# Perceiver layer: cross-attention over a long context, self-attention, gated feed-forward

A Trainium2 kernel in raw Bass, and a series of changes to it. Each change is traced through the code, then its result is given.

The kernel projects 14 context blocks of 896 positions to keys and values, stores them in DRAM scratch, and scores each block once with the upper halves of the keys to find row maxima. A second pass loads the keys back into three rotating `stacks` buffers, where three of every four partitions hold key parts and the fourth holds ones. From block 2 on the vector engine splits each loaded row into high and low parts through the `signed` buffers, and the tensor engine then scores the block. Self-attention and a feed-forward with rounded weights follow. The engines run separate streams ordered only by semaphores, and much SBUF is reused between phases: `third`, freed just before `stacks` is allocated, lies under `stacks[:, 0]`.

## The inputs

The reference program's inputs, by name, type and shape:

~~~text
x: float32 [1, 128, 256]
ctx_1024: float32 [1, 12544, 256]
mask_BxSxS2_bf0: bool [1, 128, 12544]
L0_xattn_Wq: float32 [256, 256]
L0_xattn_bq: float32 [256]
L0_xattn_Wk: float32 [256, 256]
L0_xattn_bk: float32 [256]
L0_xattn_Wv: float32 [256, 256]
L0_xattn_bv: float32 [256]
L0_attn_Wqvk: float32 [256, 768]
L0_attn_Wo: float32 [256, 256]
L0_ffn_w_gate: float32 [768, 256]
L0_ffn_w_up: float32 [768, 256]
L0_ffn_w_down: float32 [256, 768]
~~~

## The kernel

This version passes the check below. Parts that the changes do not touch are left out, as marked.

~~~python
import concourse.bass as bass
from concourse import mybir
from contextlib import ExitStack
H = 16
HD = 16
D = H * HD
Q = 128
SK = 12544
F = 768
P = 128
DC = D // P
KT = SK // P
T = 7
NB = KT // T
BK = T * P
HK = BK // 2
HT = H // DC
PR = H // 2
SLOTS = 3
STRIDE = SLOTS + 1
SR = 96
VW = HD + 1
TILE_ROWS = P // 4
PAIR_ROWS = P // 2
MAX_ROWS = (32, 96)
NG = H // 2
PIECES = 4
UP = (6, 8)
GROUPS = [range(g + w * UP[0], g + UP[0] + w * UP[1]) for g in range(0, T * PR, sum(UP)) for w in range(2)]
UNITS = len(GROUPS)
SLOTS_P = 4
BUFS = 3
WHOLE = 2
V_TILES = [range(t, min(t + 2, T)) for t in range(0, T, 2)]
NV = len(V_TILES)
PROJECTIONS = (("k", 0, 0), None, ("v", 0), None, ("k", 0, 1), None, ("v", 1), None,
               ("k", 1, 0), None, ("v", 2), None, ("k", 1, 1), None, ("v", 3), None)
ROOT_GUESS = 1597463007.0
LEAST = -3.0e38
MAGIC = 12582912.0
TILE_PARTS = (slice(0, 1), slice(1, 3), slice(3, 6))
EPS = 1e-5
BIG = -float(2 ** 60)
BLOCK = 32
FT = F // P
FH = F // 2
LAG = NG // 2
PREPARE_SLOT = 9
WARM_FIRST = 9
WARM_OPEN = 2
WARM_FOLD = 23
WARM_PASS = 5
WARM_SELF = (0, 0, 0, 1)
WARM = (14, 10, 7, 8, 9, 13, 6, 2)
def perceiver_layer(nc: bass.Bass, x_d, ctx_d, maskn_d, maskt_d, wqn_d, wqr_d, bqn_d, bqr_d, wk_d, bk_d, wv_d, bv_d,
# ... lines 56 to 58 left out
    ALU, ACT, AX = mybir.AluOpType, mybir.ActivationFunctionType, mybir.AxisListType
    k_d = nc.dram_tensor("k_scratch", [NB, DC, P, BK], f32, kind="Internal").ap()
    k_lo_d = nc.dram_tensor("k_lo_scratch", [WHOLE, DC, P, BK], f32, kind="Internal").ap()
    v_d = nc.dram_tensor("v_scratch", [NB, P, T * H * VW], f32, kind="Internal").ap()
    with ExitStack() as stack_of_contexts:
        enter = stack_of_contexts.enter_context
        def sb(name, shape, dt=f32):
            return enter(nc.sbuf_tensor(name, shape, dt))
        def sem(name):
            return enter(nc.semaphore(name))
# ... lines 69 to 74 left out
        WN = 3 * DC * F
        w_raw = early[:, 0:WN]
        late = early[:, WN:WN + 4096]
        with nc.sbuf_tensor("third", [P, PR * BK], f32) as third_area:
            third = third_area[:, :]
        stacks = sb("stacks", [P, BUFS, PR, BK], f32r)
        k_full = third[:, 0:2 * DC * BK].rearrange("p (b m k) -> p b m k", b=2, m=DC)
        k_upper = third[:, 0:2 * DC * BK].bitcast(bf16).rearrange("p (b m k h) -> p b m k h", b=2, m=DC, h=2)[:, :, :, :, 1]
        ctx_bufs = (ctx_t, third[:, 2 * DC * BK:3 * DC * BK])
        k_lo = third[:, 3 * DC * BK:].rearrange("p (m k) -> p m k", m=DC)
        ctx_parts = stacks[:, 2, :, :].rearrange("p (b c l) k -> p b c l k", b=2, c=2)
        ctx_hi, ctx_lo = ctx_parts[:, :, 0], ctx_parts[:, :, 1]
        middle = sb("middle", [P, 4 * 8 * Q])
        mask_all = middle[:, 0:SK // 4].bitcast(i32)
        probs = [area[:, n * UP[0] * 2 * Q:(UP[0] + n * UP[1]) * 2 * Q] for area in (middle, late) for n in range(2)]
        v_in = sb("v_in", [P, 2 * T * H * VW])
        v_ring = v_in[:, :].rearrange("p (b t h w) -> p b t h w", b=2, t=T, h=H)
        w_kv = v_in[:, 2 * PR * Q:2 * PR * Q + 2 * DC * D]
        q_pair = sb("q_pair", [P, 2, DC, Q], bf16)
        q_stack = sb("q_stack", [P, PR, 2, Q], f32r)
# ... lines 95 to 135 left out
        ps_a = enter(nc.psum_tensor("ps_a", [P, 7, 512], f32))
        ps_k = enter(nc.psum_tensor("ps_k", [P, 512], f32))
        ps_v = ps_a[:, 6, :]
        UNIT_BANK = (0, UP[0] // 2)
# ... lines 140 to 156 left out
        v_back = [sem(f"v_back{i}") for i in range(2)]
        out_stored = sem("out_stored")
        consts_set, row_mask_clear, rows_ready, x3_ready, bias_ready, eye_spread = (
            sem(n) for n in ("consts_set", "row_mask_clear", "rows_ready", "x3_ready", "bias_ready", "eye_spread"))
        ctx_hi_ready, ctx_split, w_split = sem("ctx_hi_ready"), sem("ctx_split"), sem("w_split")
        shared_scored = sem("shared_scored")
        max_copied, run_taken = sem("max_copied"), sem("run_taken")
        k_projected, v_projected, v_evacuated = (sem(n) for n in ("k_projected", "v_projected", "v_evacuated"))
        hi_ready, lo_ready = sem("hi_ready"), sem("lo_ready")
        rounded, stack_split, third_filled = sem("rounded"), sem("stack_split"), sem("third_filled")
        max_scored, max_taken = sem("max_scored"), sem("max_taken")
        row_max_ready, max_rows_ready = sem("row_max_ready"), sem("max_rows_ready")
        first_rows_set, second_rows_set = sem("first_rows_set"), sem("second_rows_set")
        scored, exp_done, prob_slots_free = (sem(n) for n in ("scored", "exp_done", "prob_slots_free"))
        q_ready, q_projected, q_copied, q_spread = sem("q_ready"), sem("q_projected"), sem("q_copied"), sem("q_spread")
        normed, transposed, transposed_copied = sem("normed"), sem("transposed"), sem("transposed_copied")
        flag_asked, flag_summed, flag_ready = sem("flag_asked"), sem("flag_summed"), sem("flag_ready")
        sums_copied, sums_turned = sem("sums_copied"), sem("sums_turned")
        weights_ready = sem("weights_ready")
# ... lines 176 to 184 left out
        up_scale_ready, up_shifted, up_clipped, up_unshifted, both_scales_ready, up_scaled = (
            sem(n) for n in ("up_scale_ready", "up_shifted", "up_clipped", "up_unshifted", "both_scales_ready", "up_scaled"))
        rows_rounded, gate_scale_ready, gate_shifted = sem("rows_rounded"), sem("gate_scale_ready"), sem("gate_shifted")
        last_scale_ready, part_shifted, part_ready, down_done, result_ready = (
            sem(n) for n in ("last_scale_ready", "part_shifted", "part_ready", "down_done", "result_ready"))
        gate_size_ready, signs_taken, signs_ready = sem("gate_size_ready"), sem("signs_taken"), sem("signs_ready")
        dve_steps = sem("dve_steps")
        s_probs_t = middle[:, H * Q:2 * H * Q].rearrange("p (j n q) -> p j n q", j=4, n=4)
        signed = [w[:, :, :, :].rearrange("p a c n -> p (a c n)")[:, 0:BK] for w in (w_hi, w_lo)]
        signed.append(early[:, WN + 4096:WN + 4096 + BK].bitcast(f32r))
        w_blocks = w_raw.rearrange("p (n b) -> p n b", b=BLOCK)
        ffn_wt = w_raw[:, DC * F:].rearrange("p (w c o) -> p w c o", w=2, c=DC)
        eye_4 = down_w[:, 0:STRIDE * P]
        down_wt = down_w[:, :].rearrange("p (t o) -> p t o", t=FT)
        q2_split = late[:, 0:2 * D].rearrange("p (e m q) -> p e m q", e=2, m=DC)
        k2_t = late[:, H * Q:H * Q + DC * Q].rearrange("p (m k) -> p m k", m=DC)
        v2_sb = late[:, 2304:2304 + H * VW].rearrange("p (h w) -> p h w", h=H)
        sums_sb = late[:, 2688:3200]
        up_q, gate_q = late[:, 0:F], late[:, F:2 * F]
# ... lines 204 to 209 left out
        def first_piece(tile, n):
            c, half = n % 2, slice(n // 2 * HK, (n // 2 + 1) * HK)
            return tile[:, c, half]
        def group_heads(u):
            m, e, n = u // 4, u // 2 % 2, u % 2
            rows = ((2, 3), (0, 1)) if n == 0 else ((0, 1), (2, 3))
            return [[(j, m * HT + 2 * j + e) for j in part] for part in rows]
        def copied_rows(u):
            return running[:, 2 * (u ^ 1):2 * (u ^ 1) + 2, :]
        def pair_scores(u, w):
            bank = w * (2 + 2 * (u % 2))
            return ps_a[:, bank:bank + 2, 0:HK]
        def cell(u, k, ab):
            if UP[u % 2] == 8:
                return 2 * ab + k // 4, k % 4
            if ab == 0:
                return (1, k) if k < 2 else (0, k - 2)
            return (2, k) if k < 4 else (1, k - 2)
        def max_rows(ab, part):
            row, a = MAX_ROWS[ab], part * PR // 2
            return (q_stack[row:row + 1, a:a + PR // 2, ab, :],
                    ps_a[row:row + 1, 3 + 2 * part:5 + 2 * part, :].rearrange("p n (a b q) -> p (n a) b q", a=2, b=2)[:, :, ab, :])
        def scored_in(slot):
            u = slot // 2
            return (1, u + LAG) if u < LAG else (0, u - LAG)
        block = enter(nc.Block())
        @block.sync
        def _(sp):
# ... lines 238 to 240 left out
            for n in range(2):
                half = slice(n * HK, (n + 1) * HK)
                sp.dma_start(ctx_t.rearrange("p (c k) -> p c k", c=DC)[:, :, half], ctx_d[0][:, :, half]).then_inc(first_in[n], 16)
            sp.dma_start(w_kv[:, DC * D:], wv_d.rearrange("p c n -> p (c n)")).then_inc(wv_in, 16)
            sp.dma_start(wqn[:], wqn_d).then_inc(wqn_in, 16)
            sp.dma_start(bk[:], bk_d).then_inc(bk_in, 16)
            sp.dma_start(bqn[:], bqn_d).then_inc(bq_in, 16)
            sp.dma_start(head_mask[:], headmask_d).then_inc(masks_in, 16)
# ... lines 249 to 260 left out
            sp.dma_start(wo[:], wo_d).then_inc(attn_w_in, 16)
            def load(s, par):
                sp.wait_ge(ctx_split, (s - 1) * PIECES)
                sp.dma_start(ctx_bufs[par], ctx_d[s]).then_inc(ctx_in[par], 16)
            def store_keys(s, par, m):
                sp.wait_ge(hi_ready, (s * DC + m + 1) * 2)
                sp.dma_start(k_d[s, m], k_full[:, par, m, :]).then_inc(hi_stored[par][m], 16)
                if isinstance(s, int) and s < WHOLE:
                    sp.wait_ge(lo_ready, (s * DC + m + 1) * 2)
                    sp.dma_start(k_lo_d[s, m], k_lo[:, m, :]).then_inc(lo_stored[m], 16)
            def store_values(s, par):
                sp.wait_ge(v_evacuated, s * NV + NV)
                sp.dma_start(v_d[s], v_new[:, par].rearrange("p t h w -> p (t h w)")).then_inc(v_stored[par], 16)
            def move(s, par):
                load(s + 2, par)
                store_keys(s, par, 0)
                store_keys(s, par, 1)
                store_values(s, par)
            for s in range(WHOLE):
# ... lines 280 to 283 left out
            def load_keys(b):
                for m in range(DC):
                    for slot in range(1, STRIDE):
                        src = (k_lo_d if slot == 2 and b < WHOLE else k_d)[b, m]
                        sp.dma_start(stacks[slot::STRIDE, (b + 1) % BUFS, m * PR // 2:(m + 1) * PR // 2, :].bitcast(f32),
                                     src.rearrange("(p r) k -> r p k", r=2 * HD)).then_inc(stack_in[b % BUFS][m], 16)
            def load_values(b):
                sp.dma_start(v_in[:, b % 2 * T * H * VW:(b % 2 + 1) * T * H * VW], v_d[b]).then_inc(v_back[b % 2], 16)
            def wait_keys_stored(b):
                for m in range(DC):
                    sp.wait_ge(hi_stored[b][m], 16)
                    sp.wait_ge(lo_stored[m], 16 * (b + 1))
            wait_keys_stored(0)
            sp.wait_ge(consts_set, 8)
            load_keys(0)
            for par in range(2):
# ... lines 300 to 302 left out
            sp.wait_ge(w_split, 2)
            sp.wait_ge(q_spread, 8)
            sp.wait_ge(v_stored[0], 16)
            load_values(0)
            wait_keys_stored(1)
            sp.wait_ge(consts_set, 9)
            load_keys(1)
            sp.wait_ge(v_stored[1], 16)
            load_values(1)
            sp.wait_ge(third_filled, DC)
            load_keys(2)
            sp.wait_ge(row_max_ready, NB + 1)
            sp.dma_start(w_raw[:, 0:DC * F], wup_d).then_inc(ffn_w_in, 16)
            sp.dma_start(w_raw[:, DC * F:2 * DC * F], wgate_d).then_inc(ffn_w_in, 16)
            sp.dma_start(w_raw[:, 2 * DC * F:], wdown_d).then_inc(ffn_w_in, 16)
            for b in range(2, NB):
                if b + 1 < NB:
                    sp.wait_ge(scored, (b - 1) * UNITS)
                    load_keys(b + 1)
# ... lines 322 to 325 left out
        def _(pool):
# ... lines 327 to 331 left out
            for n, (fill, value) in enumerate(fills[:-2]):
                nc.gpsimd.memset(fill, value).then_inc(consts_set, 1)
                pool.wait_ge(consts_set, n + 1)
            def split_context(s, par, first):
                for n in range(PIECES):
                    pool.wait_ge(ctx_hi_ready, s * PIECES + n + 1)
                    if not first:
                        pool.wait_ge(run_taken, (s - 2) * NG + LAG + 2 * n)
                    c, half = n // 2, slice(n % 2 * HK, (n % 2 + 1) * HK)
                    nc.gpsimd.tensor_tensor(ctx_lo[:, par, c, half], ctx_bufs[par][:, c * BK:(c + 1) * BK][:, half],
                                            ctx_hi[:, par, c, half].bitcast(f32), ALU.subtract).then_inc(ctx_split, 1)
            def load_rows(s, par, first):
                if not first:
                    pool.wait_ge(mask_in[par], (s - par) * 8)
                    pool.wait_ge(max_scored, (s - 1) * NG)
                pool.dma_start(mask_b[:, par, :], maskn_d[s].bitcast(u8)).then_inc(mask_in[par], 16)
            def spread_queries(ab):
                nc.gpsimd.tensor_scalar(q_stack[:, :, ab, :], qr, row_mask[:, ab:ab + 1], 1.0, ALU.mult,
                                        ALU.mult).then_inc(q_spread, 1)
                nc.gpsimd.tensor_scalar(qh, qr, row_mask[:, 2 + ab:3 + ab], 1.0, ALU.mult, ALU.mult).then_inc(q_spread, 1)
                pool.wait_ge(q_spread, 4 * ab + 1)
                nc.gpsimd.tensor_scalar(q_stack[:, :, ab, :], q_stack[:, :, ab, :].bitcast(f32), row_mask[:, 4:5], 1.0,
                                        ALU.mult, ALU.mult).then_inc(q_spread, 1)
                pool.wait_ge(q_spread, 4 * ab + 3)
                nc.gpsimd.tensor_tensor(q_stack[:, :, ab, :], q_stack[:, :, ab, :].bitcast(f32), qh,
                                        ALU.add).then_inc(q_spread, 1)
                pool.wait_ge(q_spread, 4 * ab + 4)
            pool.wait_ge(mask_all_in[1], 16)
            load_rows(0, 0, True)
            load_rows(1, 1, True)
            pool.wait_ge(ctx_split, PIECES)
            split_context(1, 1, True)
            pool.wait_ge(q_copied, 1)
            pool.wait_ge(rows_ready, 1)
            spread_queries(0)
            spread_queries(1)
            split_context(2, 0, False)
            load_rows(2, 0, False)
            for n, (fill, value) in enumerate(fills[-2:]):
                nc.gpsimd.memset(fill, value).then_inc(consts_set, 1)
                pool.wait_ge(consts_set, len(fills) - 1 + n)
            split_context(3, 1, False)
            load_rows(3, 1, False)
            with pool.Fori(2, NB // 2) as i:
                split_context(i * 2, 0, False)
                load_rows(i * 2, 0, False)
                split_context(i * 2 + 1, 1, False)
                load_rows(i * 2 + 1, 1, False)
            pool.wait_ge(v_projected, NB * NV)
            pool.wait_ge(ctx_split, NB * PIECES)
            nc.gpsimd.memset(stacks[:, 2, :, :].bitcast(f32), 1.0).then_inc(consts_set, 1)
            pool.wait_ge(max_scored, NB * NG)
            for b in range(2):
                pool.wait_ge(mask_in[b], NB * 8)
                pool.dma_start(mask_b[:, b, :], maskt_d[b].bitcast(u8)).then_inc(mask_t_in[b], 16)
            with pool.Fori(1, NB // 2) as i:
                for par in range(2):
                    b = i * 2 + par
                    pool.wait_ge(mask_t_in[par], i * 16)
                    pool.wait_ge(scored, (b - 1) * UNITS)
                    pool.dma_start(mask_b[:, par, :], maskt_d[b].bitcast(u8)).then_inc(mask_t_in[par], 16)
        @block.scalar
        def _(act):
            def high_piece(s, par, n):
                c, half = n // 2, slice(n % 2 * HK, (n % 2 + 1) * HK)
                act.wait_ge(ctx_in[par], s * 8 + par * 8)
                nc.scalar.copy(ctx_hi[:, par, c, half], ctx_bufs[par][:, c * BK:(c + 1) * BK][:, half]).then_inc(ctx_hi_ready, 1)
            def root(nth):
                act.wait_ge(variance_ready, nth)
                nc.scalar.activation(small[:, 2:3], stats[:, 9:10], ACT.Sqrt, bias=magic[:, 2:3]).then_inc(root_ready, 1)
            def high_weights(part, arrived):
                act.wait_ge(arrived, 16)
                nc.scalar.copy(w_hi[:, part].rearrange("p c n -> p (c n)"),
                               w_kv[:, part * DC * D:(part + 1) * DC * D]).then_inc(w_high, 1)
            act.wait_ge(consts_set, 6)
            nc.scalar.activation(stats[:, 20:21], magic[:, 0:1], ACT.Sqrt)
            act.wait_ge(eye_in, 16)
            nc.scalar.copy(eye_4.rearrange("p (n s) -> p n s", s=STRIDE),
                           eye[:, :].unsqueeze(2).to_broadcast([P, P, STRIDE])).then_inc(eye_spread, 1)
            root(1)
            nc.scalar.activation(stats[:, 21:22], magic[:, 1:2], ACT.Exp)
# ... lines 413 to 419 left out
            def evacuate_keys(s, par, m, n, first):
                act.wait_ge(k_projected, (s * DC + m) * 2 + n + 1)
                if not first and n == 0:
                    act.wait_ge(hi_stored[par][m], (s - par) * 8)
                keys = k_full[:, par, m, n * HK:(n + 1) * HK]
                nc.scalar.activation(keys.bitcast(f32r) if first else keys, ps_k[:, 0:HK], ACT.Identity,
                                     bias=bk[:, m:m + 1]).then_inc(hi_ready, 1)
            def evacuate_values(s, par, k):
                act.wait_ge(v_projected, s * NV + k + 1)
                tiles = V_TILES[k]
                nc.scalar.copy(v_new[:, par, tiles[0]:tiles[-1] + 1, :, 0:HD],
                               ps_v[:, 0:len(tiles) * D].rearrange("p (t h d) -> p t h d", t=len(tiles), h=H)
                               ).then_inc(v_evacuated, 1)
            def copy_scores(s, u):
                act.wait_ge(max_scored, s * NG + u + 1)
                if isinstance(s, int) and s == 0:
                    nc.scalar.copy(copied_rows(u), pair_scores(u, 0)).then_inc(run_taken, 1)
                else:
                    act.wait_ge(run_taken, s * NG + u - 1)
                    nc.scalar.copy(staged[:, u % 2], pair_scores(u, 0)).then_inc(max_copied, 1)
            def evacuate(s, par, first=False, ahead=2):
                if not (isinstance(s, int) and s < 2):
                    act.wait_ge(max_scored, (s - 1) * NG)
                    act.wait_ge(v_stored[par], (s - par) * 8)
                for slot, work in enumerate(PROJECTIONS):
                    if first and slot == PREPARE_SLOT:
                        act.wait_ge(causal_in, 16)
                        nc.scalar.copy(causal_b[:], causal[:]).then_inc(eyes_set, 1)
                    if slot % 2:
                        continue
                    if work[0] == "v":
                        evacuate_values(s, par, work[1])
                        if first and work[1] == 0:
                            nc.scalar.mul(big_eye[:], eye[:], BIG).then_inc(eyes_set, 1)
                            nc.scalar.copy(eye_b[:], eye[:]).then_inc(eyes_set, 1)
                        if first and work[1] == 1:
                            high_piece(1, 1, 0)
                            high_piece(1, 1, 1)
                            act.wait_ge(q_projected, 2)
                            nc.scalar.copy(qr.rearrange("p a q -> p (a q)"),
                                           ps_a[:, 4:6, :].rearrange("p a n -> p (a n)")).then_inc(q_copied, 1)
                            high_piece(1, 1, 2)
                            high_piece(1, 1, 3)
                    else:
                        evacuate_keys(s, par, work[1], work[2], isinstance(s, int) and s < 2)
                        if first and slot == 0:
                            act.wait_ge(bq_in, 16)
                            nc.scalar.mul(bqs[:], bqn[:], HD ** -0.5).then_inc(bias_ready, 1)
                            act.wait_ge(bias_ready, 1)
                            act.wait_ge(q_projected, 1)
                            for m in range(DC):
                                nc.scalar.activation(x3[:, m * Q:(m + 1) * Q], ps_a[:, 1, m * Q:(m + 1) * Q], ACT.Identity,
                                                     bias=bqs[:, m:m + 1], scale=HD ** -0.5).then_inc(x3_ready, 1)
                    of_last, u = scored_in(slot)
                    if not (of_last and first):
                        copy_scores(s - of_last, u)
                    if not first and ahead > 0 and slot in (2, 6, 10):
                        if slot == 2:
                            act.wait_ge(v_projected, s * NV)
                        high_piece(s + 1, 1 - par, slot // 4 + 1)
                    if ahead > 1 and slot == 14:
                        act.wait_ge(v_projected, s * NV + 3)
                        high_piece(s + 2, par, 0)
            evacuate(0, 0, first=True)
            evacuate(1, 1)
            with act.Fori(1, NB // 2 - 1) as i:
                evacuate(i * 2, 0)
                evacuate(i * 2 + 1, 1)
            evacuate(NB - 2, 0, ahead=1)
            evacuate(NB - 1, 1, ahead=0)
            for u in range(LAG, NG):
                copy_scores(NB - 1, u)
            act.wait_ge(max_scored, NB * NG)
            for m in range(DC):
                for par in range(2):
                    act.wait_ge(hi_stored[par][m], 16 * NB // 2)
                act.wait_ge(lo_stored[m], 16 * WHOLE)
            act.wait_ge(ctx_split, NB * PIECES)
            for m in range(DC):
                nc.scalar.activation(stacks[:, 0, m * PR // 2:(m + 1) * PR // 2, :].rearrange("p a (n k) -> p (a n) k", n=2),
                                     zeros_b[:, 0:HK].unsqueeze(1).to_broadcast([P, PR, HK]), ACT.Identity,
                                     bias=ones_c[:]).then_inc(third_filled, 1)
            act.wait_ge(q_spread, 8)
            for part in range(2):
                act.wait_ge(max_rows_ready, 2 * part + 2)
                nc.scalar.mul(*max_rows(0, part), 1.0).then_inc(first_rows_set, 1)
            for par in range(2):
                act.wait_ge(v_stored[par], 16 * NB // 2)
            with act.Fori(0, NB // 2) as i:
                for u in range(2 * UNITS):
                    n = i * 2 * UNITS + u
# ... lines 511 to 530 left out
            act.wait_ge(transposed, 3)
            nc.scalar.copy(xt[:, :, :].rearrange("p c q -> p (c q)"), ps_k[:, 0:D]).then_inc(transposed_copied, 1)
            act.wait_ge(gate_scale_ready, 1)
            nc.scalar.activation(gate_q[:, FH:F], ps_a[:, 3, 0:FH], ACT.Identity, bias=magic[:, 0:1],
# ... lines 535 to 540 left out
            nc.scalar.activation(up_q.rearrange("p (n f) -> p n f", n=2), ps_a[:, 0:2, 0:FH], ACT.Identity,
                                 bias=magic[:, 0:1], scale=small[:, 13:14]).then_inc(up_shifted, 1)
            act.wait_ge(up_clipped, 1)
            nc.scalar.activation(up_q, up_q, ACT.Identity, bias=magic[:, 1:2]).then_inc(up_unshifted, 1)
            act.wait_ge(up_unshifted, 1)
            act.wait_ge(both_scales_ready, 1)
# ... lines 547 to 556 left out
        def _(dve):
            steps = [0]
            def link(instruction):
                steps[0] += 1
                instruction.then_inc(dve_steps, 1)
                dve.wait_ge(dve_steps, steps[0])
# ... lines 563 to 572 left out
            def copy_turned(nth, psum):
                dve.wait_ge(transposed, nth)
                nc.vector.tensor_copy(xt[:, :, :].rearrange("p c q -> p (c q)"), psum).then_inc(transposed_copied, 1)
# ... lines 576 to 579 left out
            def low_piece(n):
                dve.wait_ge(ctx_hi_ready, n + 1)
                nc.vector.tensor_tensor(first_piece(ctx_lo[:, 0], n), first_piece(ctx_bufs[0].rearrange("p (c k) -> p c k", c=DC), n),
                                        first_piece(ctx_hi[:, 0], n).bitcast(f32), ALU.subtract).then_inc(ctx_split, 1)
            def low_weights(part):
                dve.wait_ge(w_high, part + 1)
                nc.vector.tensor_tensor(w_lo[:, part].rearrange("p c n -> p (c n)"), w_kv[:, part * DC * D:(part + 1) * DC * D],
                                        w_hi[:, part].rearrange("p c n -> p (c n)").bitcast(f32),
                                        ALU.subtract).then_inc(w_split, 1)
            low_piece(0)
            low_piece(1)
            low_weights(0)
            low_weights(1)
            dve.wait_ge(bk_in, 16)
            def low_keys(s, par, m, n):
                half = slice(n * HK, (n + 1) * HK)
                dve.wait_ge(hi_ready, (s * DC + m) * 2 + n + 1)
                if n == 0 and not (isinstance(s, int) and s == 0):
                    dve.wait_ge(lo_stored[m], s * 16)
                nc.vector.scalar_tensor_tensor(k_lo[:, m, half].bitcast(f32r), ps_k[:, 0:HK], bk[:, m:m + 1],
                                               k_full[:, par, m, half], ALU.add,
                                               ALU.subtract).then_inc(lo_ready, 1)
            low_keys(0, 0, 0, 0)
            low_piece(2)
            low_piece(3)
            dve.wait_ge(masks_in, 16)
            link(nc.vector.tensor_reduce(parity_mask[:], head_mask[:, :].rearrange("p (j e) -> p e j", e=2), AX.X, ALU.max))
            dve.wait_ge(x3_ready, DC)
            nc.vector.tensor_tensor(q_pair[:, :, :, :].rearrange("p e m q -> p e (m q)"),
                                    x3[:, :].unsqueeze(1).to_broadcast([P, 2, D]),
                                    parity_mask[:, :].unsqueeze(2).to_broadcast([P, 2, D]), ALU.mult).then_inc(q_ready, 1)
            nc.vector.memset(row_max, LEAST).then_inc(row_max_ready, 1)
            def ask_flag(n):
                dve.wait_ge(mask_all_in[n], 16)
                nc.vector.tensor_reduce(flag_f[:, n:n + 1], mask_all[:, n * SK // 8:(n + 1) * SK // 8], AX.X,
                                        ALU.max).then_inc(flag_asked, 1)
# ... lines 616 to 624 left out
            def maximum(s, par, u):
                known = isinstance(s, int)
                dve.wait_ge(max_scored, s * NG + u + 1)
                nc.vector.tensor_reduce(block_max[:, 2 * u:2 * u + 2, par], pair_scores(u, 1), AX.X, ALU.max).then_inc(max_taken, 1)
                if not (known and s == 0):
                    if u % LAG == 0:
                        dve.wait_ge(run_taken, (s - 1) * NG + LAG + u)
                    dve.wait_ge(max_copied, (s - 1) * NG + u + 1)
                    nc.vector.tensor_tensor(copied_rows(u), copied_rows(u), staged[:, u % 2], ALU.max).then_inc(run_taken, 1)
            def fold_block_maxima(s, par):
                dve.wait_ge(max_taken, s * NG + NG)
                dve.wait_ge(row_max_ready, s + 1)
                nc.vector.tensor_tensor(row_max, row_max, block_max[:, :, par], ALU.max).then_inc(row_max_ready, 1)
# ... lines 638 to 651 left out
            for u in range(LAG, NG):
                maximum(NB - 1, 1, u)
            dve.wait_ge(run_taken, NB * NG)
            dve.wait_ge(max_taken, NB * NG)
            dve.wait_ge(row_max_ready, NB)
            width = HK // 2
# ... lines 658 to 662 left out
            nc.vector.tensor_reduce(neg_max[:], block_max[:, :, :], AX.X, ALU.max,
                                    negate=True).then_inc(row_max_ready, 1)
            dve.wait_ge(q_spread, 8)
            for part in range(2):
                dve.wait_ge(max_rows_ready, 2 * part + 2)
                nc.vector.tensor_scalar(*max_rows(1, part), 1.0, None, ALU.mult).then_inc(second_rows_set, 1)
            link(nc.vector.tensor_reduce(slot_is[:], eye[:, :].rearrange("p (r s) -> p s r", s=STRIDE), AX.X, ALU.add))
            link(nc.vector.tensor_scalar(hi_sign[:], slot_is[:, 2:3], -2.0, 1.0, ALU.mult, ALU.add))
            link(nc.vector.tensor_tensor(hi_sign[:], hi_sign[:], slot_is[:, 0:1], ALU.subtract))
            for par in range(2):
                dve.wait_ge(v_stored[par], 16 * NB // 2)
            def arrived(b, m):
                dve.wait_ge(stack_in[b % BUFS][m], b // BUFS * 48 + 48)
            def round_row(b, a):
                if a % (PR // 2) == 0:
                    arrived(b, a // (PR // 2))
                if (b - WHOLE) * PR + a >= len(signed):
                    dve.wait_ge(stack_split, (b - WHOLE + 1) * PR + a - len(signed) + 1)
                nc.vector.tensor_scalar(signed[((b - WHOLE) * PR + a) % len(signed)], stacks[:, (b + 1) % BUFS, a, :].bitcast(f32), hi_sign[:], slot_is[:, 0:1],
                                        ALU.mult, ALU.add).then_inc(rounded, 1)
            def split_stack(b):
                round_row(b, 0)
                for a in range(PR):
                    if a + 1 < PR:
                        round_row(b, a + 1)
                    dve.wait_ge(rounded, (b - WHOLE) * PR + a + 1)
                    row = stacks[:, (b + 1) % BUFS, a, :]
                    nc.vector.scalar_tensor_tensor(row, row.bitcast(f32), slot_is[:, 2:3], signed[((b - WHOLE) * PR + a) % len(signed)].bitcast(f32), ALU.mult,
                                                   ALU.add).then_inc(stack_split, 1)
            scale_b = w_scale[:, :].unsqueeze(2).to_broadcast([P, WN // BLOCK, BLOCK])
            rec_b = w_rec[:, :].unsqueeze(2).to_broadcast([P, WN // BLOCK, BLOCK])
            for m in range(DC):
                arrived(1, m)
            nc.vector.memset(peak[:], 0.0).then_inc(stack_split, PR)
            split_stack(2)
            dve.wait_ge(ffn_w_in, 48)
            link(nc.vector.tensor_reduce(w_scale[:], w_blocks, AX.X, ALU.max, apply_absolute_value=True))
            split_stack(3)
            link(nc.vector.tensor_scalar(w_scale[:], w_scale[:], 1.0 / 7.0, 1e-12, ALU.mult, ALU.max))
            link(nc.vector.reciprocal(w_rec[:], w_scale[:]))
            split_stack(4)
            link(nc.vector.tensor_tensor(w_blocks, w_blocks, rec_b, ALU.mult))
            split_stack(5)
            split_stack(6)
            link(nc.vector.tensor_scalar(w_raw, w_raw, MAGIC, MAGIC, ALU.add, ALU.subtract))
            split_stack(7)
            split_stack(8)
            link(nc.vector.tensor_scalar(w_raw, w_raw, 7.0, -8.0, ALU.min, ALU.max))
            split_stack(9)
            split_stack(10)
            link(nc.vector.tensor_tensor(w_blocks, w_blocks, scale_b, ALU.mult))
            for b in range(11, NB):
                split_stack(b)
            link(nc.vector.transpose(down_w[:], w_raw[:, 2 * DC * F:]))
            link(nc.vector.transpose(w_raw[:, 2 * DC * F:], w_raw[:, DC * F:2 * DC * F]))
            nc.vector.transpose(w_raw[:, DC * F:2 * DC * F], w_raw[:, 0:DC * F]).then_inc(weights_ready, 1)
            dve.wait_ge(bv_in, 16)
            link(nc.vector.tensor_tensor(x1[:], x0[:], bv[:], ALU.add))
            dve.wait_ge(prob_slots_free, NB * UNITS + SLOTS_P)
            for half in range(2):
                nc.vector.tensor_copy(sums_sb[:, half * D:(half + 1) * D], attended[:, half * D:(half + 1) * D]
                                      ).then_inc(sums_copied, 1)
# ... lines 725 to 734 left out
            nc.vector.tensor_tensor(q2_split.rearrange("p e m q -> p e (m q)"),
                                    ps_a[:, 4, 0:D].unsqueeze(1).to_broadcast([P, 2, D]),
                                    parity_mask[:, :].unsqueeze(2).to_broadcast([P, 2, D]), ALU.mult).then_inc(q2_copied, 1)
            for j in range(4):
                dve.wait_ge(self_scored, 1)
                nc.vector.tensor_reduce(self_max[:, 4 * j:4 * j + 4], ps_a[:, j, :].rearrange("p (n k) -> p n k", n=4),
                                        AX.X, ALU.max, negate=True).then_inc(self_max_ready, 1)
            for half in range(2):
                dve.wait_ge(self_attended, half + 1)
                nc.vector.tensor_copy(sums_sb[:, half * D:(half + 1) * D], ps_a[:, half, half * D:(half + 1) * D]
                                      ).then_inc(self_copied, 1)
# ... lines 746 to 754 left out
            dve.wait_ge(wv_turned, 1)
            nc.vector.tensor_copy(xt[:, :, :].rearrange("p c q -> p (c q)"), ps_k[:, 0:D]).then_inc(wv_copied, 1)
            dve.wait_ge(wo_done, 1)
            link(nc.vector.tensor_tensor(x2[:], ps_x[:, 0:D], x1[:], ALU.add))
            def ask_peak(views):
                for n, view in enumerate(views):
                    last = nc.vector.tensor_reduce(peak[:, n:n + 1], view, AX.X, ALU.max, apply_absolute_value=True)
                last.then_inc(peak_ready, 1)
            def scales(nth, count, at):
                dve.wait_ge(peak_spread, nth)
                link(nc.vector.tensor_reduce(small[:, at:at + 1], ps_x[:, 0:count * P], AX.X, ALU.max))
                link(nc.vector.tensor_scalar(small[:, at:at + 1], small[:, at:at + 1], 1.0 / 32767.0, 1e-12,
                                             ALU.mult, ALU.max))
                return nc.vector.reciprocal(small[:, at + 1:at + 2], small[:, at:at + 1])
            def shift_up(dst, src, at):
                return nc.vector.tensor_scalar(dst, src, small[:, at + 1:at + 2], MAGIC, ALU.mult, ALU.add)
            def limit(dst):
                return nc.vector.tensor_scalar(dst, dst, MAGIC + 32767.0, MAGIC - 32768.0, ALU.min, ALU.max)
# ... lines 773 to 779 left out
            link(limit(turned_rows))
            nc.vector.tensor_scalar(turned_rows, turned_rows, MAGIC, small[:, 8:9], ALU.subtract, ALU.mult).then_inc(rows_rounded, 1)
            up_ps, gate_ps = ps_a[:, 0:2, 0:FH], ps_a[:, 2:4, 0:FH]
            for n in range(2):
# ... lines 784 to 790 left out
            link(limit(gate_q))
            nc.vector.tensor_scalar(gate_q, gate_q, MAGIC, small[:, 8:9], ALU.subtract, ALU.mult).then_inc(gate_ready, 1)
            dve.wait_ge(ffn_projected, 4)
            ask_peak([up_ps[:, n, :] for n in range(2)])
# ... lines 795 to 798 left out
            dve.wait_ge(gate_size_ready, 1)
            nc.vector.tensor_tensor_reduce(hidden, sig, gate_size, 1.0, 0.0, ALU.mult, ALU.max, peak[:, 0:1]).then_inc(peak_ready, 1)
            dve.wait_ge(up_shifted, 1)
            limit(up_q).then_inc(up_clipped, 1)
            link(scales(4, 1, 8))
            nc.vector.tensor_scalar(small[:, 14:15], small[:, 8:9], small[:, 12:13], None, ALU.mult).then_inc(both_scales_ready, 1)
            link(shift_up(hidden, hidden, 8))
            link(nc.vector.tensor_scalar(hidden, hidden, MAGIC + 32767.0, MAGIC, ALU.min, ALU.subtract))
# ... lines 807 to 884 left out
            def keep_clock(bank, count):
                for _ in range(count):
                    nc.tensor.matmul(bank, zeros_b[:, 0:P], zeros_b[:], start=True, stop=True)
# ... lines 888 to 926 left out
                def slots(s, par, which):
                    for slot in which:
                        project(s, par, slot)
                        of_last, u = scored_in(slot)
                        score_for_max(s - of_last, (1 - par) if of_last else par, u, masked)
                def step(s, par):
                    pe.wait_ge(ctx_split, (s + 1) * PIECES)
                    slots(s, par, range(0, H, 2))
# ... lines 935 to 991 left out
                def arrive(b, j):
                    pe.wait_ge(stack_split, b * PR)
                    if masked:
                        pe.wait_ge(mask_t_in[j % 2], (b - j % 2) * 8 + 16)
# ... lines 996 to 1028 left out
                def turn_rows(nth):
                    pe.wait_ge(normed, nth)
                    for c in range(DC):
                        last = nc.tensor.transpose(ps_k[:, c * Q:(c + 1) * Q], xn[:, c * P:(c + 1) * P], eye[:])
                    last.then_inc(transposed, 1)
# ... lines 1034 to 1040 left out
                def project_rows(out, at):
                    for c in range(DC):
                        last = nc.tensor.matmul(out, wqvk[:, c, at:at + P], xt[:, c, :], start=(c == 0), stop=(c == DC - 1))
                    return last
# ... lines 1045 to 1063 left out
                def causal_terms(js):
                    for j in js:
                        nc.tensor.matmul(flipped_banks[j], causal_b[:], big_eye[:].unsqueeze(1).to_broadcast([P, 4, Q]),
                                         start=True, stop=False, skip_group_check=True)
# ... lines 1068 to 1074 left out
                def lower(j):
                    pe.wait_ge(self_max_ready, j + 1)
                    for n in range(4):
                        at = 4 * j + n
                        last = nc.tensor.matmul(flipped_banks[j][:, n * Q:(n + 1) * Q], self_max[:, at:at + 1].to_broadcast([P, P]),
                                                eye_b[:], start=False, stop=True, skip_group_check=True)
                    last.then_inc(self_lowered, 1)
# ... lines 1082 to 1109 left out
                def spread_peaks(nth, count):
                    pe.wait_ge(peak_ready, nth)
                    for n in range(count):
                        last = nc.tensor.matmul(ps_x[:, n * P:(n + 1) * P], peak[:, n:n + 1].to_broadcast([P, P]), eye[:],
                                                start=True, stop=True)
                    last.then_inc(peak_spread, 1)
# ... lines 1116 to 1147 left out
def kernel(x, ctx_1024, mask_BxSxS2_bf0, L0_xattn_Wq, L0_xattn_bq, L0_xattn_Wk, L0_xattn_bk, L0_xattn_Wv, L0_xattn_bv,
# ... lines 1149 to 1152 left out
    def chunks(w):
        return np.ascontiguousarray(np.asarray(w).reshape(-1, P, np.asarray(w).shape[1]).transpose(1, 0, 2))
    def squares(w):
        n_out, n_in = np.asarray(w).shape
        w = np.asarray(w).reshape(n_out // 32, 32, n_in // P, P // 32, 32)
        return w.transpose(3, 1, 2, 0, 4).reshape(P, n_in // P * n_out)
    def words(a):
        return np.ascontiguousarray(a).view(np.int32)
# ... lines 1161 to 1188 left out
    for name, a in arrays.items():
        a = np.ascontiguousarray(a)
        inputs[f"in_{name}"] = a
        args.append(nc.dram_tensor(f"in_{name}", a.shape, mybir.dt.from_np(a.dtype), kind="ExternalInput").ap())
    out = nc.dram_tensor("out", (Q, D), mybir.dt.float32, kind="ExternalOutput").ap()
# ... lines 1194 to 1197 left out
~~~

## The check

Each version is built for the chip and then run in the instruction-level simulator with its race detector on. The run must end, and the outputs must be finite and agree with the reference within bounds. A version can fail by a data race (a PSUM bank conflict among them), a semaphore race, a deadlock, NaN or inf, wrong values, a read of memory that it has not written, or a refusal by the build. The simulator fills memory that was never written with NaN and refuses most reads of bytes that still belong to an earlier tile.

## Change 1, to the kernel above

~~~diff
--- before.py
+++ after.py
@@ -163,7 +163,7 @@
         max_copied, run_taken = sem("max_copied"), sem("run_taken")
         k_projected, v_projected, v_evacuated = (sem(n) for n in ("k_projected", "v_projected", "v_evacuated"))
         hi_ready, lo_ready = sem("hi_ready"), sem("lo_ready")
-        rounded, stack_split, third_filled = sem("rounded"), sem("stack_split"), sem("third_filled")
+        rounded, stack_split = sem("rounded"), sem("stack_split")
         max_scored, max_taken = sem("max_scored"), sem("max_taken")
         row_max_ready, max_rows_ready = sem("row_max_ready"), sem("max_rows_ready")
         first_rows_set, second_rows_set = sem("first_rows_set"), sem("second_rows_set")
@@ -191,7 +191,6 @@
         dve_steps = sem("dve_steps")
         s_probs_t = middle[:, H * Q:2 * H * Q].rearrange("p (j n q) -> p j n q", j=4, n=4)
         signed = [w[:, :, :, :].rearrange("p a c n -> p (a c n)")[:, 0:BK] for w in (w_hi, w_lo)]
-        signed.append(early[:, WN + 4096:WN + 4096 + BK].bitcast(f32r))
         w_blocks = w_raw.rearrange("p (n b) -> p n b", b=BLOCK)
         ffn_wt = w_raw[:, DC * F:].rearrange("p (w c o) -> p w c o", w=2, c=DC)
         eye_4 = down_w[:, 0:STRIDE * P]
@@ -309,7 +308,7 @@
             load_keys(1)
             sp.wait_ge(v_stored[1], 16)
             load_values(1)
-            sp.wait_ge(third_filled, DC)
+            sp.wait_ge(consts_set, 10)
             load_keys(2)
             sp.wait_ge(row_max_ready, NB + 1)
             sp.dma_start(w_raw[:, 0:DC * F], wup_d).then_inc(ffn_w_in, 16)
@@ -381,6 +380,12 @@
             pool.wait_ge(ctx_split, NB * PIECES)
             nc.gpsimd.memset(stacks[:, 2, :, :].bitcast(f32), 1.0).then_inc(consts_set, 1)
             pool.wait_ge(max_scored, NB * NG)
+            for par in range(2):
+                for m in range(DC):
+                    pool.wait_ge(hi_stored[par][m], 16 * NB // 2)
+            for m in range(DC):
+                pool.wait_ge(lo_stored[m], 16 * WHOLE)
+            nc.gpsimd.memset(stacks[:, 0, :, :].bitcast(f32), 1.0).then_inc(consts_set, 1)
             for b in range(2):
                 pool.wait_ge(mask_in[b], NB * 8)
                 pool.dma_start(mask_b[:, b, :], maskt_d[b].bitcast(u8)).then_inc(mask_t_in[b], 16)
@@ -489,16 +494,6 @@
             evacuate(NB - 1, 1, ahead=0)
             for u in range(LAG, NG):
                 copy_scores(NB - 1, u)
-            act.wait_ge(max_scored, NB * NG)
-            for m in range(DC):
-                for par in range(2):
-                    act.wait_ge(hi_stored[par][m], 16 * NB // 2)
-                act.wait_ge(lo_stored[m], 16 * WHOLE)
-            act.wait_ge(ctx_split, NB * PIECES)
-            for m in range(DC):
-                nc.scalar.activation(stacks[:, 0, m * PR // 2:(m + 1) * PR // 2, :].rearrange("p a (n k) -> p (a n) k", n=2),
-                                     zeros_b[:, 0:HK].unsqueeze(1).to_broadcast([P, PR, HK]), ACT.Identity,
-                                     bias=ones_c[:]).then_inc(third_filled, 1)
             act.wait_ge(q_spread, 8)
             for part in range(2):
                 act.wait_ge(max_rows_ready, 2 * part + 2)
@@ -697,22 +692,14 @@
             split_stack(2)
             dve.wait_ge(ffn_w_in, 48)
             link(nc.vector.tensor_reduce(w_scale[:], w_blocks, AX.X, ALU.max, apply_absolute_value=True))
-            split_stack(3)
+            for b in range(3, NB):
+                split_stack(b)
             link(nc.vector.tensor_scalar(w_scale[:], w_scale[:], 1.0 / 7.0, 1e-12, ALU.mult, ALU.max))
             link(nc.vector.reciprocal(w_rec[:], w_scale[:]))
-            split_stack(4)
             link(nc.vector.tensor_tensor(w_blocks, w_blocks, rec_b, ALU.mult))
-            split_stack(5)
-            split_stack(6)
             link(nc.vector.tensor_scalar(w_raw, w_raw, MAGIC, MAGIC, ALU.add, ALU.subtract))
-            split_stack(7)
-            split_stack(8)
             link(nc.vector.tensor_scalar(w_raw, w_raw, 7.0, -8.0, ALU.min, ALU.max))
-            split_stack(9)
-            split_stack(10)
             link(nc.vector.tensor_tensor(w_blocks, w_blocks, scale_b, ALU.mult))
-            for b in range(11, NB):
-                split_stack(b)
             link(nc.vector.transpose(down_w[:], w_raw[:, 2 * DC * F:]))
             link(nc.vector.transpose(w_raw[:, 2 * DC * F:], w_raw[:, DC * F:2 * DC * F]))
             nc.vector.transpose(w_raw[:, DC * F:2 * DC * F], w_raw[:, 0:DC * F]).then_inc(weights_ready, 1)
~~~

The fill of `stacks[:, 0]` with ones moves from the scalar engine to a `gpsimd` memset counted by `consts_set`, `signed` drops to two buffers, and every `split_stack` from block 3 on precedes the rest of the weight rounding. Two things are to be checked: whether the waits before that memset cover every access to the buffers in `third`, and whether `round_row` overwrites a `signed` buffer only after its last read.

`third` holds `k_full`, the second `ctx_bufs` entry and `k_lo`. Each `hi_stored[par][m]` counts 7 stores of 16, so 112 means that every DMA read of `k_full` has ended, and each store followed `hi_ready`, the scalar engine's write. `lo_stored[m]` at 32 closes both `k_lo` stores, which follow the `lo_ready` of `low_keys`. `ctx_split` at 56 closes the context buffer, because `split_context` runs after `ctx_hi_ready`, and `high_piece` raises that after the arrival. `max_scored` at 112 covers the scoring matmuls. The memset is the tenth `consts_set` increment, and SP waits for 10 before `load_keys(2)` writes that buffer.

Number the rows i = `(b - WHOLE) * PR + a`. `round_row` writes `signed[i % 2]` and from i = 2 waits for `stack_split` at 8 + i - 1. The memset of `peak` adds 8, and splitting row j brings the count to 9 + j. The wait is therefore met when row i - 2, the buffer's last reader, has been split. That instruction is already issued, since `split_stack` rounds only one row ahead. Both places hold.

Verdict: it passes the check.

Result: the version passed the check.

## Change 2, on top of change 1

~~~diff
--- before.py
+++ after.py
@@ -191,6 +191,7 @@
         dve_steps = sem("dve_steps")
         s_probs_t = middle[:, H * Q:2 * H * Q].rearrange("p (j n q) -> p j n q", j=4, n=4)
         signed = [w[:, :, :, :].rearrange("p a c n -> p (a c n)")[:, 0:BK] for w in (w_hi, w_lo)]
+        signed.append(early[:, WN + 4096:WN + 4096 + BK].bitcast(f32r))
         w_blocks = w_raw.rearrange("p (n b) -> p n b", b=BLOCK)
         ffn_wt = w_raw[:, DC * F:].rearrange("p (w c o) -> p w c o", w=2, c=DC)
         eye_4 = down_w[:, 0:STRIDE * P]
@@ -682,7 +683,7 @@
                         round_row(b, a + 1)
                     dve.wait_ge(rounded, (b - WHOLE) * PR + a + 1)
                     row = stacks[:, (b + 1) % BUFS, a, :]
-                    nc.vector.scalar_tensor_tensor(row, row.bitcast(f32), slot_is[:, 2:3], signed[((b - WHOLE) * PR + a) % len(signed)].bitcast(f32), ALU.mult,
+                    nc.vector.scalar_tensor_tensor(row, row.bitcast(f32), slot_is[:, 2:3], signed[a % 2].bitcast(f32), ALU.mult,
                                                    ALU.add).then_inc(stack_split, 1)
             scale_b = w_scale[:, :].unsqueeze(2).to_broadcast([P, WN // BLOCK, BLOCK])
             rec_b = w_rec[:, :].unsqueeze(2).to_broadcast([P, WN // BLOCK, BLOCK])
~~~

A third buffer, taken from `early`, is appended to `signed`, and `split_stack` now picks the buffer it reads by `a % 2`. Two things are to be checked: whether the columns of `early` behind the third buffer are free while the stacks are split, and whether `split_stack` reads, for every block and row, the buffer that `round_row` wrote for that row.

`WN` is 3 * 2 * 768 = 4608, so the appended slice covers columns 8704 to 9599 of `early`; `w_raw` ends at column 4608 and `late` at 8704. What decides here does not depend on those columns, because it lies in which buffer is read.

`round_row` now writes `signed[i % 3]`, with i = `(b - WHOLE) * PR + a`, while `split_stack` reads `signed[a % 2]`. In block 2, i equals a. Rows 0 and 1 agree: `w_hi` and `w_lo` are written and read. Row 2 is rounded into the new buffer, but its split reads `signed[0]`, which is `w_hi`.

Just before that split, `round_row(b, a + 1)` issues row 3, and 3 % 3 = 0, so row 3 is rounded into `w_hi`. It waits for `stack_split` at 9, which row 0's split supplies. The split of row 2 waits for `rounded` at 3, the rounding of rows 0 to 2, while row 3's rounding is the fourth. The read of `w_hi` is thus unordered against a write still in flight: a data race. Whichever value it finds belongs to row 0 or row 3, so the keys are wrong on a chip as well.

Verdict: it fails with a data race.

Result: the version failed with a data race.

~~~text
RaceCondition: Single-core race (core 0)
READ(w_hi) without proper synchronization with prior op WRITE(w_hi) which is DVE instruction #279, but this READ is only synchronized with DVE instructions through #277.
Prior Instruction I-1460 : DVE TensorScalarPtr wait:S[stack_split]>=9 out=[dt.float32r@w_hi_set:[[1024, 128], [1, 896]]] in=[dt.float32@stacks_set+2688:[[21504, 128], [1, 896]], dt.float32@hi_sign_set:[[1, 128], [1, 1]], dt.float32@slot_is_set:[[4, 128], [1, 1]]] op0=AluOpType.mult reverse0=False op1=AluOpType.add reverse1=False apply_transpose=False is_tensor_scalar_addr=False is_scalar_tensor_tensor=False is_tensor_tensor_scan=False negate_second_output=False  update:S[rounded]++1
[cut]
~~~

## Change 3, on top of change 1

~~~diff
--- before.py
+++ after.py
@@ -82,7 +82,7 @@
         k_upper = third[:, 0:2 * DC * BK].bitcast(bf16).rearrange("p (b m k h) -> p b m k h", b=2, m=DC, h=2)[:, :, :, :, 1]
         ctx_bufs = (ctx_t, third[:, 2 * DC * BK:3 * DC * BK])
         k_lo = third[:, 3 * DC * BK:].rearrange("p (m k) -> p m k", m=DC)
-        ctx_parts = stacks[:, 2, :, :].rearrange("p (b c l) k -> p b c l k", b=2, c=2)
+        ctx_parts = stacks[:, 1, :, :].rearrange("p (b c l) k -> p b c l k", b=2, c=2)
         ctx_hi, ctx_lo = ctx_parts[:, :, 0], ctx_parts[:, :, 1]
         middle = sb("middle", [P, 4 * 8 * Q])
         mask_all = middle[:, 0:SK // 4].bitcast(i32)
~~~

The context halves `ctx_hi` and `ctx_lo` are placed in `stacks[:, 1]` in place of `stacks[:, 2]`. Two things are to be checked: whether every access to `ctx_hi` and `ctx_lo` is ordered before the DMAs of `load_keys(0)` write `stacks[:, 1]`, and whether the rows of `stacks[:, 1]` that `load_keys` does not write hold their constants when block 0 is scored.

`load_keys(0)` writes buffer `(b + 1) % BUFS` = 1. The gates printed directly ahead of it are block 0's stores and `consts_set` at 8. Pool reaches 8 before it issues `split_context(3, 1, False)`, so these gates do not order the later splits.

`consts_set` 9 is the memset of `stacks[:, 2]`, so `fills` supplies 8, the last two from the `fills[-2:]` loop after `load_rows(2, 0, False)`. The gate of 8 makes them buffer 1's ones, for the partitions that `range(1, STRIDE)` skips. Just earlier, `split_context(2, 0, False)` reads `ctx_hi[:, 0]`, now in buffer 1, and raises `ctx_split` from 8 to 12. Before the fill Pool waits on `ctx_hi_ready`, `run_taken`, `mask_in[0]` and `max_scored` at 8, never on that `ctx_split`. The fill overwrites `ctx_hi` with no order after the read: a data race.

Each Q7 core takes its own partitions in order, by the GPSIMD page of the Trainium skill, but a chip is harmed too. The tensor engine starts block 2 only at `ctx_split` 12, for which the fill does not wait, and `split_context(3, 1, False)` then overwrites ones in rows 6 and 7.

Verdict: it fails with a data race.

Result: the version failed with a data race.

~~~text
RaceCondition: Single-core race (core 0)
WRITE(stacks) without proper synchronization with prior op READ(stacks) which is Pool instruction #26, but this WRITE is only synchronized with Pool instructions through #25.
Prior Instruction I-388 :  PL TensorTensor wait:S[run_taken]>=4 out=[dt.float32r@stacks_set+8960:[[21504, 128], [1, 448]]] in=[dt.float32@early_set:[[10080, 128], [1, 448]], dt.float32@stacks_set+7168:[[21504, 128], [1, 448]]] op=AluOpType.subtract  update:S[ctx_split]++1
Current Instruction I-401 :  PL Memset out=[dt.float32@stacks_set+7168:[[21504, 128], [1, 3584]]] mode=Const constant=1065353216  update:S[consts_set]++1
~~~
